# A change to a kernel

A Trainium2 kernel in raw Bass. Each change is traced through the code before it is run; then its result is given, and at the end why.

## The inputs

The reference program's inputs, by name, type and shape:

~~~text
L0_attn_x: float32 [4, 1024, 128]
L0_attn_w_q: float32 [128, 128]
L0_attn_w_k: float32 [128, 128]
L0_attn_w_v: float32 [128, 128]
L0_ffn_wg: float32 [128, 8]
L0_ffn_W: float32 [8, 128, 128]
L0_ffn_b: float32 [8, 128]
L1_attn_Wu: float32 [128, 128]
L1_attn_bu: float32 [128]
L1_attn_Wv: float32 [128, 128]
L1_attn_bv: float32 [128]
L1_attn_W1: float32 [64, 64]
L1_attn_b1: float32 [64]
L1_attn_W2: float32 [64, 64]
L1_attn_b2: float32 [64]
L1_attn_W3: float32 [64, 128]
L1_attn_b3: float32 [128]
L1_attn_Wo: float32 [128, 128]
L1_attn_bo: float32 [128]
L1_ffn_Wg: float32 [128, 8]
L1_ffn_W1: float32 [8, 128, 256]
L1_ffn_b1: float32 [8, 256]
L1_ffn_W2: float32 [8, 256, 128]
L1_ffn_b2: float32 [8, 128]
~~~

## The kernel

This version passes the check below. Parts that the changes do not touch are left out, as marked.

~~~python
from contextlib import ExitStack
import numpy as np
import concourse.bass as bass
from concourse import mybir
F32 = mybir.dt.float32
BF16 = mybir.dt.bfloat16
I32 = mybir.dt.int32
ALU = mybir.AluOpType
ACT = mybir.ActivationFunctionType
X = mybir.AxisListType.X
P = 128
D = 128
B, L = 4, 1024
T = B * L
NT = T // P
J = L // P
E = 8
CAP = T // E
H1 = 256
ROWW = D + 1
SLOTS0 = E * CAP
TILES0 = SLOTS0 // P
UNROLL = 8
TILES1 = -(-(2 * T // P + E - 1) // UNROLL) * UNROLL
SLOTS1 = TILES1 * P
FAR = 65536.0
FO = 64
# ... lines 28 to 36 left out
SCALE = float(D) ** -0.5
# ... lines 38 to 47 left out
def dft_matrices():
# ... lines 49 to 74 left out
    lay = lambda m: np.ascontiguousarray(m.transpose(2, 0, 1, 3).reshape(P, -1), np.float32)
    return lay(fw), lay(iv)
def rope_tables():
    theta = np.float32(10000.0 ** (-2.0 * (np.arange(D // 2) - 1.0) / D))
    ang = np.arange(L, dtype=np.float32)[:, None] * theta.astype(np.float32)[None, :]
# ... lines 80 to 82 left out
    return np.ascontiguousarray(np.stack([co, si], 1).reshape(P, -1), np.float32)
def position_table():
    pos = np.arange(L, dtype=np.float32)[:, None]
    div = np.exp(np.arange(0, FO, 2, dtype=np.float32) * np.float32(-(np.log(np.float32(10000.0)) / np.float32(FO))),
                 dtype=np.float64).astype(np.float32)
    ang = (pos * div.astype(np.float32)).astype(np.float32).astype(np.float64)
    pe = np.zeros((L, FO), np.float32)
# ... lines 90 to 92 left out
def constants():
    c = np.zeros((P, NCONST), np.float32)
    p = np.arange(P)
    put = lambda name, v: c.__setitem__((slice(None), slice(*CONST[name])), np.broadcast_to(v, (P, CONST[name][1] - CONST[name][0])))
    put("ident", np.eye(P))
# ... lines 98 to 103 left out
    t = np.arange(L, dtype=np.float32).reshape(J, P).T
    put("decay", 0.5 * np.exp(np.float32(-0.01) * t))
    put("minus_half", -0.5)
    put("tile_no", np.repeat(np.arange(TILES1), E))
    token = np.arange(T).reshape(NT, P).T
    c = c.view(np.int32)
    for name, v in (("token", token), ("token2", 2 * token), ("token2b", 2 * token + 1)):
        c[:, slice(*CONST[name])] = v
    return c.view(np.float32)
R0_REL, R0_OH, R0_CUM = 2, 6, 11
# ... lines 114 to 120 stand in the diff
GATES_AT = (27, 30, 31)
PARTS = (slice(0, 96), slice(32, 64), slice(64, 96), slice(64, 96))
# ... lines 123 to 130 stand in the diff
def turn(l, n):
    return 16 * (n // RING[l] + 1) + l * LAYER_TURNS
def projections_at(n):
# ... lines 134 to 147 left out
def conv_dve_at(n):
    return 1 if 0 <= n < HALF * N_BACK else 0
def conv_pe_at(n):
    if 0 <= n < 2 * NC - INV_BEFORE:
        return [("inv", INV_BEFORE + n)]
    for h in range(HALF):
        k = n - (N_BACK * (h + 1) + 1)
        if 0 <= k <= 4:
            return ([("yt", 4 * h + k)] if k < 4 else []) + ([("wo", 4 * h + k - 1)] if k else [])
# ... lines 157 to 163 stand in the diff
            return ctx.enter_context(nc.sbuf_tensor(name, shape, dt))
        def ps(name, shape):
            return ctx.enter_context(nc.psum_tensor(name, shape, F32))
        def sem(name):
            return ctx.enter_context(nc.semaphore(name))
        slots0 = nc.dram_tensor("slots0", (SLOTS0, ROWW), F32, kind="Internal").ap()
        slots1 = nc.dram_tensor("slots1", (SLOTS1, ROWW), F32, kind="Internal").ap()
        moe0 = nc.dram_tensor("moe0", (T, D), F32, kind="Internal").ap()
        moe1 = nc.dram_tensor("moe1", (2 * T, D), F32, kind="Internal").ap()
        xres = sb("xres", [P, NT, D])
        row = sb("row", [P, NT, ROWW])
        xT = sb("xT", [P, T])
        cst = sb("cst", [P, NCONST])
        identb = sb("identb", [P, P], BF16)
        beforeb = sb("beforeb", [P, P], BF16)
# ... lines 179 to 189 stand in the diff
        wo = sb("wo", [P, D])
        mats = sb("mats", [P, NC, 4, P])
        hspec = sb("hspec", [P, NC, 2, D])
        hspec0 = sb("hspec0", [P, 2, 2, D])
        stats = sb("stats", [P, NT, 6])
        mv = sb("mv", [P, NT, 2])
        rstd = sb("rstd", [P, NT])
        veps = sb("veps", [P, NT])
# ... lines 198 to 209 stand in the diff
        expl = sb("expl", [P, E, NT])
        oh1 = sb("oh1", [P, E, NT])
        oh2 = sb("oh2", [P, E, NT])
# ... lines 213 to 230 left out
        ecnt = sb("ecnt", [1, TILES1])
        expert = sb("expert", [1, TILES1], I32)
# ... lines 233 to 240 left out
        rope = part(2 * L, "p (a m) -> p a m", a=2)
# ... lines 242 to 246 left out
        rrec = part(NT)
        y0 = part(J * D, "p (j d) -> p j d", d=D)
        qk = [part(2 * L, "p (a m) -> p a m", a=2) for _ in range(2)]
# ... lines 250 to 257 stand in the diff
        filt_uv = hg[:, 0:4 * D].rearrange("p (s a w) -> p s a w", s=2, w=D)
        f1w, f2w = fw_small[0:FO, 0:FO], fw_small[0:FO, FO:2 * FO]
        f3w = fw_small[0:FO + 1, 2 * FO:2 * FO + D]
        f1b, f2b = fw_small[0:FO, 2 * FO + D:2 * FO + D + 1], fw_small[0:FO, 2 * FO + D + 1:2 * FO + D + 2]
        place[0] = 0
        uu = part(NT * D, "p (i d) -> p i d", d=D)
        vv = [part(J * W, "p (j w) -> p j w", w=W) for _ in range(HALF)]
# ... lines 265 to 269 left out
        pmf = part(8 * W)
        pm = pmf.rearrange("p (a j w) -> p a j w", a=2, w=W)
        prod = [[a.rearrange("p (a w) -> p a w", w=W) for a in pair] for pair in (
# ... lines 273 to 282 stand in the diff
        SB = [S[0][:, 0, :], S[0][:, 1, :], S[1][:, 0, :], S[1][:, 1, :]]
        TO = [TP[0][:, :], TP[1][:, :], O[0][:, :], O[1][:, :]]
        def col(name, shape=None, **kw):
# ... lines 286 to 293 left out
        ident = col("ident")
        x_loaded = [sem(f"x_loaded{g}") for g in range(B)]
        cst_loaded = sem("cst_loaded")
        w_a_loaded = sem("w_a_loaded")
        filt_loaded = sem("filt_loaded")
        fw_loaded = sem("fw_loaded")
# ... lines 300 to 306 stand in the diff
        casts_done = sem("casts_done")
        ones_done = sem("ones_done")
        ids_done = sem("ids_done")
# ... lines 310 to 328 left out
        rad_f = sem("rad_f")
# ... lines 330 to 350 left out
        xs_loaded = [sem(f"xs_loaded{m}") for m in range(RING[0])]
        sent_back = [sem(f"sent_back{m}") for m in range(RING[0])]
        e_t = [sem(f"e_t{l}") for l in range(2)]
# ... lines 354 to 360 stand in the diff
        y0_loaded = sem("y0_loaded")
        y0_used = sem("y0_used")
# ... lines 363 to 368 left out
        expert_ready = sem("expert_ready")
# ... lines 370 to 408 left out
        T_AT = {use: u for u, use in enumerate(T_USES)}
        O_AT = {use: u for u, use in enumerate(O_USES)}
        SECOND = [n for n in range(NT) if n % J >= 4]
        def t_bank(*use):
            return TP[T_AT[use] % 2]
        def o_bank(*use):
            return O[O_AT[use] % 2]
        def pt_full_at(n, c):
            return sum(use[0] == "p" for use in T_USES[:T_AT[("p", n, c)] + 1])
        def wait_emptied(eng, uses, u):
            if u < 2:
                return
            kind, n, *c = uses[u - 2]
            if kind == "p":
                eng.wait_ge(*((pt_dve, SECOND.index(n) + 1) if c[0] else (pt_act, n + 1)))
            else:
                if kind == "t":
                    n += 2 * B
                if kind == "h":
                    n = 4 * n + 3
                eng.wait_ge({"h": filt_v_done, "x": e_xT[0], "f": fs_free, "t": tr_free, "g": lg1_done, "o": o_done, "y": e_ys[0]}[kind], n + 1)
        C_USES = [("inv", v) for v in range(INV_BEFORE, 2 * NC)]
        for h in range(HALF):
            for q in range(4 * h, 4 * h + 4):
                C_USES += [("yt", q)] + ([("wo", q - 1)] if q > 4 * h else [])
            C_USES.append(("wo", 4 * h + 3))
        C_AT = {use: u for u, use in enumerate(C_USES)}
        def c_bank(*use):
            return SB[2 + C_AT[use] % 2]
        def wait_c_emptied(eng, *use):
            if C_AT[use] >= 2:
                kind, n = C_USES[C_AT[use] - 2]
                eng.wait_ge({"inv": b_free, "yt": yt_free, "wo": wo_done}[kind], n + 1)
# ... lines 442 to 448 left out
        for use in S_USES:
            slot = use[1] % 2 if use[0] == "s" else (use[1] + 1) % 2
            LAST_S[use] = seen.get(slot)
            seen[slot] = use
        def wait_sent_back(eng, l, n):
            eng.wait_ge(sent_back[n % RING[l]], turn(l, n))
        def wait_hidden(eng, n):
            eng.wait_ge(e_hd if n % 2 else e_ha, n // 2 + 1)
        def radix_forward(eng, steps, count, v, a, pm_, ej_, uv_):
            tt, stt = eng.tensor_tensor, eng.scalar_tensor_tensor
            def did(ins):
                ins.then_inc(steps, 1)
                count[0] += 1
                return count[0]
            def after(step):
                eng.wait_ge(steps, step)
# ... lines 465 to 522 left out
        def _(sp):
            xv = x_in.rearrange("b (j p) d -> b p j d", p=P)
            for g in range(B):
                sp.dma_start(xres[:, J * g:J * (g + 1), :], xv[g]).then_inc(x_loaded[g], 16)
                if g == 0:
                    sp.dma_start(cst[:, :], cst_in).then_inc(cst_loaded, 16)
                    sp.dma_start(wvg, wvg_in).then_inc(w_a_loaded, 16)
            sp.dma_start(mats[:, :, :, :], fw_in).then_inc(fw_loaded, 16)
            sp.dma_start(wqk, wqk_in).then_inc(rope_loaded, 16)
# ... lines 532 to 539 stand in the diff
                    sp.dma_start(dst[i * P:(i + 8) * P, :].rearrange("(i p) w -> p i w", p=P),
                                 xs[:, :, :]).then_inc(prefilled, 16)
# ... lines 542 to 564 stand in the diff
                if g:
                    sp.wait_ge(y0_used, J * g)
                sp.dma_start(y0, moe0[g * L:(g + 1) * L, :].rearrange("(j p) d -> p j d", p=P)).then_inc(y0_loaded, 16)
# ... lines 568 to 576 stand in the diff
            for q in range(NT // 4):
                sp.dma_start(moe_back[q], moe1[q * 1024:(q + 1) * 1024, :].rearrange(
                    "(i p k) d -> p i k d", p=P, k=2)).then_inc(back_loaded[q], 16)
            ov = out.rearrange("b (j p) d -> p (b j) d", p=P)
            for q in range(NT // 4):
                if q in POOL_SUMS:
                    sp.wait_ge(out_ready_pool, POOL_SUMS.index(q) + 1)
                else:
                    sp.wait_ge(out_ready, q - sum(r < q for r in POOL_SUMS) + 1)
                sp.dma_start(ov[:, 4 * q:4 * q + 4, :], xres[:, 4 * q:4 * q + 4, :]).then_inc(stored, 16)
            sp.wait_ge(stored, 16 * (NT // 4))
        @block.gpsimd
        def _(pool):
            pool.memset(xs[:, :, 0:D], 0.0).then_inc(fill_ready, 1)
            pool.memset(xs[:, :, D:ROWW].bitcast(I32), 1 << 24).then_inc(fill_ready, 1)
# ... lines 592 to 594 left out
            ids = row[:, :, D:ROWW].rearrange("p i w -> p (i w)").bitcast(I32)
# ... lines 596 to 602 left out
            def scatter_rows(dst, slots, bound, done, tiles=range(NT)):
                for i in tiles:
                    pool.indirect_dma_start(dst[:, :], bass.IndirectOffsetOnAxis(ap=slots[:, i:i + 1], axis=0),
                                            row[:, i, :], None, bounds_check=bound,
# ... lines 607 to 613 stand in the diff
                    ys[:, n % UNROLL, :], None, bounds_check=bound, oob_is_err=False).then_inc(sent_back[m], 16)
            n_pool = [0]
            def times_x_plus_x(t):
                for op in (ALU.mult, ALU.add):
                    pool.tensor_tensor(t[0:FO, :], t[0:FO, :], hx[0:FO, :], op).then_inc(f_pool, 1)
# ... lines 619 to 621 left out
            def filter_cubic(k):
                pool.wait_ge(f_act, 3 * k + 2)
                times_x_plus_x(ht)
            def filter_gelu(k):
                pool.wait_ge(f_act, 3 * k + 3)
                times_x_plus_x(hg)
# ... lines 628 to 639 left out
            scatter_rows(slots0, slot0, SLOTS0 - 1, sent0)
            for k in range(TILES0):
# ... lines 642 to 688 left out
        def _(act):
            act.dma_start(fw_small[0:FO + 1, :], fsmall_in).then_inc(filt_loaded, 16)
            act.dma_start(pe_sb[0:FO, :], pe_in).then_inc(filt_loaded, 16)
            act.wait_ge(cst_loaded, 16)
            for o, name in ((identb, "ident"), (beforeb, "before"), (maskb, "mask")):
                act.activation(o[:, :], col(name), ACT.Copy).then_inc(casts_done, 1)
            def take_transposes(k0):
                for u in range(2):
                    act.wait_ge(tr_full, k0 + u + 1)
                    act.activation(xT[:, 512 * ((k0 + u) % 8):512 * ((k0 + u) % 8) + 512], TP[u][:, :],
                                   ACT.Copy).then_inc(tr_free, 1)
            def take_values(g):
                take_transposes(2 * g)
                for u in range(4):
# ... lines 703 to 705 left out
                    pv = O[n % 2][:, 0:2 * VGW].rearrange("p (i w) -> p i w", w=VGW)
                    act.activation(vsb[:, i:i + 2, :], pv[:, :, 0:D], ACT.Copy)
                    act.activation(lg[:, :, i:i + 2].rearrange("p e i -> p i e"), pv[:, :, D:VGW],
                                   ACT.Copy).then_inc(vg_free, 1)
            def filter_layer(k):
                act.wait_ge(f_full, k + 1)
                act.activation(hx[0:FO, :], S[k][0:FO, :, :].rearrange("p a m -> p (a m)"), ACT.Identity,
                               bias=(f1b, f2b)[k], scale=(1.0, 0.5)[k]).then_inc(f_act, 1)
                act.wait_ge(f_act, 3 * k + 1)
                act.activation(ht[0:FO, :], hx[0:FO, :], ACT.Square, scale=float(np.sqrt(0.044715))).then_inc(f_act, 1)
            def filter_tanh(k):
                act.wait_ge(f_pool, 4 * k + 2)
                act.activation(hg[0:FO, :], ht[0:FO, :], ACT.Tanh, scale=float(np.sqrt(2 / np.pi))).then_inc(f_act, 1)
# ... lines 719 to 727 left out
            def filter_values():
                act.wait_ge(f_full, 3)
                for j in range(J):
                    act.activation(filt_v[:, j, :], t_bank("h", j // 4)[:, (j % 4) * D:(j % 4) * D + D], ACT.Copy,
                                   scale=col("decay")[:, j:j + 1]).then_inc(filt_v_done, 1)
            def filter_spectrum(u):
                act.wait_ge(fs_full, u + 1)
                act.activation(hspec[:, 2 * u:2 * u + 2, :, :].rearrange("p c a d -> p (c a d)"),
                               t_bank("f", u)[:, :], ACT.Copy).then_inc(fs_free, 1)
            def filter_class0():
                act.wait_ge(fs_free, 4)
                for a in range(2):
                    act.activation(hspec0[:, a, :, :], hspec[:, 0, a, :].unsqueeze(1).to_broadcast([P, 2, D]),
                                   ACT.Copy).then_inc(hspec_done, 1)
                act.wait_ge(hspec_done, 2)
# ... lines 743 to 749 stand in the diff
            def exp_rows(n):
                i = n % J
                act.wait_ge(bias_done, n + 1)
                if n >= 2:
                    act.wait_ge(pt_full, pt_full_at(n - 2, (i - 2) % J // 4))
                act.activation(prob[n % 2][:, 0:(i + 1) * P],
                               S[n % 2][:, :, :].rearrange("p a m -> p (a m)")[:, 0:(i + 1) * P], ACT.Exp,
                               bias=negmax[:, n:n + 1], scale=SCALE,
                               accum_out=rsum[:, n:n + 1]).then_inc(exp_done, 1)
            def take_pt(n):
# ... lines 760 to 763 left out
                act.activation(pT[n % 2][:, 0:k, :].rearrange("p j q -> p (j q)"), t_bank("p", n, 0)[:, 0:k * P],
                               ACT.Copy).then_inc(pt_act, 1)
            def norm_rows(g, third):
                act.wait_ge(nbias_done, g + 1)
                for i in range(J * g + 3 * third, J * g + min(3 * third + 3, J)):
                    act.activation(row[:, i, 0:D], xres[:, i, :], ACT.Identity, bias=nbias[:, i:i + 1],
                                   scale=rstd[:, i:i + 1]).then_inc(xn_done, 1)
            def take_gates(g):
                for u in (2 * g, 2 * g + 1):
                    act.wait_ge(tr_full, 2 * B + u + 1)
                    act.activation(xT[:, 512 * u:512 * u + 512], t_bank("t", u)[:, :], ACT.Copy).then_inc(tr_free, 1)
                act.wait_ge(g_full, g + 1)
                act.activation(lg[:, :, J * g:J * g + J].rearrange("p e i -> p i e"),
                               o_bank("g", g)[:, 0:J * E].rearrange("p (i e) -> p i e", e=E), ACT.Copy).then_inc(lg1_done, 1)
            exp_rows(0)
            for n in range(NT):
# ... lines 780 to 795 left out
                for e in expert0_at(n):
                    act.wait_ge(e_t[0], e + 1)
                    if e >= 2:
                        act.wait_ge(e_y[0], e - 1)
                    act.activation(xsT0[e % 2], t_bank("x", e)[:, :], ACT.Copy).then_inc(e_xT[0], 1)
            def take_projection(u):
# ... lines 802 to 805 left out
                act.activation(o, SB[u % 4].rearrange("p (t d) -> p t d", d=D), ACT.Copy).then_inc(uv_taken, 1)
# ... lines 807 to 817 left out
            def take_inverse(v):
                act.wait_ge(b_full, v + 1)
                act.activation(spec[v // NC][:, v % NC, :, :].rearrange("p a w -> p (a w)"),
                               TO[v % 4] if v < INV_BEFORE else c_bank("inv", v), ACT.Copy).then_inc(b_free, 1)
            def take_y(q):
                act.wait_ge(yt_full, q + 1)
# ... lines 824 to 858 stand in the diff
                        take_y(k)
            for q in range(NT // 4):
                act.wait_ge(back_loaded[q], 16)
                for t in range(4):
                    i = 4 * q + t
                    last = act.activation(moe_back[q][:, t, 1, :], moe_back[q][:, t, 1, :], ACT.Copy,
# ... lines 865 to 867 left out
        def _(pe):
            def mm(o, lhsT, rhs, start=True, stop=True):
                return pe.matmul(o, lhsT, rhs, start=start, stop=stop)
            def transpose_tokens(k):
                for u in range(2):
# ... lines 873 to 875 left out
                    for q in range(4):
                        i = 4 * (n % 8) + q
                        pe.wait_ge(xn_done, NT * (k // B) + i + 1)
                        last = pe.transpose(TP[u][:, q * P:(q + 1) * P], row[:, i, 0:D], ident)
                    last.then_inc(tr_full, 1)
            def values_and_gates(g):
                for u in range(4):
# ... lines 883 to 886 left out
                    for q in range(2):
                        i = 2 * n + q
                        last = mm(O[n % 2][:, q * VGW:(q + 1) * VGW], xT[:, i * P:(i + 1) * P], wvg)
                    last.then_inc(vg_full, 1)
            def routing_counts(k):
# ... lines 892 to 896 left out
                mm(O[0][:, 0:E * NT], beforeb[:, :], oh)
                mm(O[0][:, E * NT:2 * E * NT], onesb[:, :], oh).then_inc(rt_mm, 1)
            def filter_layer(k):
                if k:
                    pe.wait_ge(f_pool, 4 * k)
                if k < 2:
                    for h in range(2):
                        r = (pe_sb[0:FO, :], hg[0:FO, :])[k][:, 512 * h:512 * h + 512]
                        last = mm(S[k][0:FO, h, :], (f1w, f2w)[k], r)
                else:
                    pe.wait_ge(twos_done, 1)
                    for j in range(J):
                        if j % 4 == 0:
                            wait_emptied(pe, T_USES, T_AT[("h", j // 4)])
                        last = mm(t_bank("h", j // 4)[:, (j % 4) * P:(j % 4) * P + P], hg[0:FO + 1, j * P:(j + 1) * P], f3w)
# ... lines 912 to 917 left out
            def filter_spectrum(u):
                pe.wait_ge(fw_loaded, 16)
                pe.wait_ge(rad_f, RAD_F)
# ... lines 921 to 924 left out
            def project(b, h):
                for u in (2 * h, 2 * h + 1):
                    n = 4 * b + u
                    slot = S[(n + 1) % 2]
# ... lines 929 to 945 left out
            def wait_scores_bank(use):
                before = LAST_S[use]
                if before is not None:
                    kind, n = before
                    pe.wait_ge(*((rope_mul, 2 * n + 2) if kind == "pr" else (exp_done, n + 1)))
# ... lines 951 to 968 left out
            def gates(g):
# ... lines 970 to 975 left out
                pe.wait_ge(l1_w_loaded, 16 * N_L1W)
# ... lines 977 to 981 left out
            def expert0_rows(e):
                wait_emptied(pe, T_USES, T_AT[("x", e)])
                for t in range(GROUP):
                    k = GROUP * e + t
                    pe.wait_ge(xs_loaded[k % RING[0]], turn(0, k))
                    last = pe.transpose(t_bank("x", e)[:, t * P:(t + 1) * P], row_slots[0][k % RING[0]][:, 0:D], ident)
                last.then_inc(e_t[0], 1)
            def expert0_out(e):
                pe.wait_ge(moe0_w_loaded, 32)
                pe.wait_ge(e_xT[0], e + 1)
# ... lines 992 to 994 left out
                last.then_inc(e_y[0], 1)
# ... lines 996 to 1052 left out
            def forward(u):
                if u % NC == 0:
                    pe.wait_ge(rad, RAD_F * (u // NC + 1))
# ... lines 1056 to 1079 left out
            def transpose_y(q):
# ... lines 1081 to 1083 left out
                for t in range(4):
                    b, j = divmod(4 * q + t, J)
                    last = pe.transpose(c_bank("yt", q)[:, t * P:(t + 1) * P],
                                        vv[b // 2][:, j, (b % 2) * D:(b % 2 + 1) * D], ident)
                last.then_inc(yt_full, 1)
            def project_y(q):
                pe.wait_ge(yt_free, q + 1)
                wait_c_emptied(pe, "wo", q)
                for t in range(4):
                    i = 4 * q + t
                    o = c_bank("wo", q)[:, t * D:(t + 1) * D]
# ... lines 1095 to 1129 stand in the diff
            tt, stt, ts = dve.tensor_tensor, dve.scalar_tensor_tensor, dve.tensor_scalar
            def norm_stats(k):
                g = k % B
# ... lines 1133 to 1139 left out
            def norm_rows(k, a=0, n=J):
                g = k % B
                dve.wait_ge(rstd_done, J * k + a + n)
                for i in range(J * g + a, J * g + a + n):
                    ts(row[:, i, 0:D], xres[:, i, :], mv[:, i, 0:1], rstd[:, i:i + 1], ALU.subtract,
# ... lines 1145 to 1156 left out
            def best_expert(src, rel_out, top, onehot):
                rstep(dve.tensor_reduce(top[:, :], ei(src), X, ALU.max))
                rstep(tt(rel_out[:, :, :], src[:, :, :], over_e(top), ALU.subtract))
# ... lines 1160 to 1165 left out
            def earlier_tokens(k):
                dve.wait_ge(rt_mm, k + 1)
                before, total = O[0][:, 0:E * NT], O[0][:, E * NT:2 * E * NT]
# ... lines 1169 to 1248 left out
            dve.memset(hg[FO:FO + 1, :], 2.0).then_inc(twos_done, 1)
# ... lines 1250 to 1267 left out
            ts(slot0[:, :], best[:, :], FAR, None, ALU.add).then_inc(slot0_ready, 1)
            def rotate(b, h):
# ... lines 1270 to 1274 left out
                for u in (2 * h, 2 * h + 1):
# ... lines 1276 to 1280 left out
                    slot = S[(n + 1) % 2]
                    tt(qk[b % 2][:, u % 2, c], slot[:, 0, :], rope[:, 0, c], ALU.mult).then_inc(rope_mul, 1)
                    tt(rtmp[:, n % 2, :], slot[:, 1, :], rope[:, 1, c], ALU.mult).then_inc(rope_mul, 1)
# ... lines 1284 to 1286 left out
            def row_max(n):
# ... lines 1288 to 1292 left out
                ts(negmax[:, n:n + 1], negmax[:, n:n + 1], SCALE, None, ALU.mult).then_inc(bias_done, 1)
# ... lines 1294 to 1306 left out
            def expert0_bias(e):
# ... lines 1308 to 1310 left out
                dve.wait_ge(e_y[0], e + 1)
                tt(ys[:, GROUP * (e % 2):GROUP * (e % 2 + 1), :], o_bank("y", e)[:, :].rearrange("p (t d) -> p t d", d=D),
                   y0[:, e, :].unsqueeze(1).to_broadcast([P, GROUP, D]), ALU.add).then_inc(e_ys[0], 1)
# ... lines 1314 to 1328 left out
            for n in range(NT):
# ... lines 1330 to 1343 left out
                if 0 <= n - SPLIT_AT < 2 * len(PARTS) - 1 and (n - SPLIT_AT) % 2:
                    k = (n - SPLIT_AT + 1) // 2
                    dve.wait_ge(split_done, k)
                    tt(bias[PARTS[k], :], bias[PARTS[k], :], biasb[PARTS[k], :], ALU.subtract).then_inc(split_sub, 1)
# ... lines 1348 to 1390 left out
            rstep(ts(cnt_t[:, :], cnt_i[:, :], 7, None, ALU.arith_shift_right))
# ... lines 1392 to 1401 left out
            rstep(tt(ecmp[:, :, :], ctile[0:1, :].unsqueeze(1).to_broadcast([1, TILES1, E]),
                     cst[0:1, CONST["tile_no"][0]:CONST["tile_no"][1]].rearrange("p (n e) -> p n e", e=E), ALU.is_le))
            rstep(dve.tensor_reduce(ecnt[:, :], ecmp[:, :, :], X, ALU.add))
            ts(expert[:, :], ecnt[:, :], float(E - 1), None, ALU.min).then_inc(expert_ready, 1)
# ... lines 1406 to 1423 left out
            for _ in radix_forward(dve, rad, n_rad, vv[0], spec[0], pm, ej, uv):
# ... lines 1425 to 1428 left out
            for u in range(2 * NC):
                product(u)
                for _ in range(RADIX_PIECES):
                    next(second, None)
# ... lines 1433 to 1440 left out
                        yield
            def add_y(q):
# ... lines 1443 to 1475 stand in the diff
            for m, q in enumerate(q for q in range(NT // 4) if q not in POOL_SUMS):
                dve.wait_ge(back_loaded[q], 16)
# ... lines 1478 to 1485 left out
def kernel(**inputs):
# ... lines 1487 to 1492 left out
    args = {
# ... lines 1494 to 1499 left out
        "wqk": np.concatenate([wq.T, wq[swap].T, wk.T, wk[swap].T], 1),
        "wvg": np.concatenate([a["L0_attn_w_v"].T, a["L0_ffn_wg"]], 1),
        "w0": a["L0_ffn_W"].transpose(2, 0, 1),
        "b0": a["L0_ffn_b"],
        "fsmall": np.concatenate([
            np.pad(np.concatenate([a["L1_attn_W1"], a["L1_attn_W2"]], 1), ((0, 1), (0, 0))),
            np.concatenate([a["L1_attn_W3"], a["L1_attn_b3"][None]], 0),
            np.pad(np.stack([a["L1_attn_b1"], a["L1_attn_b2"]], 1), ((0, 1), (0, 0)))], 1),
        "wv": a["L1_attn_Wv"],
        "wu": a["L1_attn_Wu"],
# ... lines 1510 to 1519 stand in the diff
    for name, v in args.items():
        v = np.ascontiguousarray(v)
        arrays[f"in_{name}"] = v
        aps.append(nc.dram_tensor(f"in_{name}", v.shape, mybir.dt.from_np(v.dtype), kind="ExternalInput").ap())
    aps.append(nc.dram_tensor("out", (B, L, D), F32, kind="ExternalOutput").ap())
    two_layer_kernel(nc, *aps)
    return run_bass_kernel_spmd(nc, [arrays], core_ids=[0]).results[0]["out"]
~~~

## The check

Each version is built for the chip and then run in the instruction-level simulator with its race detector on. The run must end, and the outputs must be finite and agree with the reference within bounds. A version can fail by a data race, a semaphore race, a deadlock, NaN or inf, wrong values, a read of memory that it has not written, or a refusal by the build. The simulator fills memory that was never written with NaN and refuses most reads of bytes that still belong to an earlier tile.

## Change 1, to the kernel above

~~~diff
--- before.py
+++ after.py
@@ -114,7 +114,7 @@
 R1_REL, R1_M2, R1_OH, R1_CUM = 17, 22, 27, 33
 RAD_F = 22
 N_FILL = (TILES0 + TILES1 + NT) // 8
-N_L1W = 2 + E + 4
+N_L1W = 4
 FILT_RADIX_AT, FILT_DFT_AT = 3, 6
 SPLIT_AT = 9
 ROWS_AT = 22
@@ -123,8 +123,10 @@
 MOE0_FROM = 8
 GROUP = CAP // P
 ADD_AT = 21
-W_RING = 3
-W_COLS = H1 + 2 + 2 * D
+W_RING = 8
+W_COLS = H1 + 2 + 3 * D
+B1_AT, W2_AT, B2_AT = H1, H1 + 2, H1 + 2 + 2 * D
+PAIRS1 = TILES1 // 2
 RING = (16, 12)
 POOL_SUMS = (2, 5)
 LAYER_TURNS = 16 * TILES0 // RING[0]
@@ -157,7 +159,7 @@
     return []
 def two_layer_kernel(nc, x_in, cst_in, rope_in, fw_in, iv_in, pe_in, wqk_in, wvg_in, w0_in, b0_in,
                      fsmall_in, wv_in, wu_in, wg1_in, bvuo_in, wo_in,
-                      w1_in, b1_in, w2_in, b2_in, out):
+                      w12_in, out):
     ctx = ExitStack()
     with ctx:
         def sb(name, shape, dt=F32):
@@ -179,11 +181,11 @@
         maskb = sb("maskb", [P, P], BF16)
         onesb = sb("onesb", [P, P], BF16)
         w0 = sb("w0", [P, E, D])
-        b2 = sb("b2", [P, E, D])
         bias = sb("bias", [P, NBIAS])
         biasb = sb("biasb", [P, NBIAS], BF16)
         pickb = sb("pickb", [P, P], BF16)
-        w12 = sb("w12", [P, E, W_COLS])
+        ring = sb("ring", [P, W_RING * W_COLS])
+        w12r = ring[:, :].rearrange("p (n h) -> p n h", h=W_COLS)
         wv = sb("wv", [P, D])
         wu = sb("wu", [P, D])
         wg1 = sb("wg1", [P, E])
@@ -198,12 +200,11 @@
         nbias = veps
         xs = sb("xs", [P, UNROLL, ROWW])
         ys = sb("ys", [P, UNROLL, D])
-        xsT = sb("xsT", [P, 2, P])
-        hT = sb("hT", [P, 2, 2, P])
-        w12r = sb("w12r", [P, W_RING, W_COLS])
+        xsT = sb("xsT", [P, 2, 2 * P])
+        hT = sb("hT", [P, 2, 4, P])
         late = sb("late", [P, TILES1 * E])
         ecmp = late[0:1, :].rearrange("p (n e) -> p n e", e=E)
-        xsT0 = [hT[:, :, :, :].rearrange("p n f q -> p (n f q)"), late[:, 0:GROUP * P]]
+        xsT0 = [hT[:, 0, :, :].rearrange("p f q -> p (f q)"), late[:, 0:GROUP * P]]
         lg = sb("lg", [P, E, NT])
         rel = sb("rel", [P, E, NT])
         score = sb("score", [P, E, NT])
@@ -250,8 +251,8 @@
         rtmp = part(2 * 512, "p (a m) -> p a m", a=2)
         prob = [part(L) for _ in range(2)]
         pT = [part(L, "p (j q) -> p j q", q=P) for _ in range(2)]
-        hx, ht, hg, pe_sb = (w12[:, :, :].rearrange("p e h -> p (e h)")[:, n * L:(n + 1) * L] for n in range(4))
-        fw_small = w12r[:, :, :].rearrange("p n h -> p (n h)")[:, 0:2 * FO + D + 2]
+        hx, ht, hg, pe_sb = (ring[:, n * L:(n + 1) * L] for n in range(4))
+        fw_small = ring[:, 4 * L:4 * L + 2 * FO + D + 2]
         filt_v, filt_spec = ys, hspec
         filt_pm = hx.rearrange("p (a j w) -> p a j w", a=2, w=D)
         filt_ej = ht[:, 0:4 * D].rearrange("p (s x w) -> p s x w", s=2, w=D)
@@ -273,10 +274,10 @@
             (ys[:, 0:4, :].rearrange("p m d -> p (m d)"), ys[:, 4:8, :].rearrange("p m d -> p (m d)")), xsT0)]
         ej = part(4 * W, "p (s x w) -> p s x w", s=2, w=W)
         uv = part(4 * W, "p (s a w) -> p s a w", s=2, w=W)
-        w12r_rows = w12r[:, :, :].rearrange("p n h -> p (n h)")[:, 0:8 * ROWW].rearrange("p (n w) -> p n w", w=ROWW)
+        ring_rows = ring[:, 4 * L:4 * L + 8 * ROWW].rearrange("p (n w) -> p n w", w=ROWW)
         w0_rows = w0[:, :, :].rearrange("p e d -> p (e d)")[:, 0:4 * ROWW].rearrange("p (n w) -> p n w", w=ROWW)
         row_slots = [[xs[:, m, :] for m in range(UNROLL)] + [a[:, m, :] for m in range(RING[l] - UNROLL)]
-                     for l, a in enumerate((w12r_rows, w0_rows))]
+                     for l, a in enumerate((ring_rows, w0_rows))]
         S = [ps(f"psS{n}", [P, 2, 512]) for n in range(2)]
         TP = [ps(f"psT{n}", [P, 512]) for n in range(2)]
         O = [ps(f"psO{n}", [P, 512]) for n in range(2)]
@@ -300,7 +301,7 @@
         rope_loaded = sem("rope_loaded")
         moe0_w_loaded = sem("moe0_w_loaded")
         l1_w_loaded = sem("l1_w_loaded")
-        b2_loaded = sem("b2_loaded")
+        bias_loaded = sem("bias_loaded")
         iv_loaded = [sem(f"iv_loaded{c}") for c in range(NC)]
         fill_ready = sem("fill_ready")
         prefilled = sem("prefilled")
@@ -354,7 +355,7 @@
         e_xT = [sem(f"e_xT{l}") for l in range(2)]
         e_y = [sem(f"e_y{l}") for l in range(2)]
         e_ys = [sem(f"e_ys{l}") for l in range(2)]
-        e_w1 = sem("e_w1")
+        w_loaded = [sem(f"w_loaded{m}") for m in range(W_RING // 2)]
         e_h = sem("e_h")
         e_ha = sem("e_ha")
         e_hd = sem("e_hd")
@@ -532,8 +533,7 @@
             sp.dma_start(rope, rope_in).then_inc(rope_loaded, 16)
             sp.dma_start(w0[:, :, :], w0_in).then_inc(moe0_w_loaded, 16)
             sp.dma_start(y0.rearrange("p j d -> p (j d)"), b0_in.rearrange("e d -> (e d)").partition_broadcast(P)).then_inc(moe0_w_loaded, 16)
-            sp.dma_start(b2[:, :, :].rearrange("p e d -> p (e d)"), b2_in.rearrange("e d -> (e d)").partition_broadcast(P)).then_inc(b2_loaded, 16)
-            sp.dma_start(bias[:, :], bvuo_in.partition_broadcast(P)).then_inc(b2_loaded, 16)
+            sp.dma_start(bias[:, :], bvuo_in.partition_broadcast(P)).then_inc(bias_loaded, 16)
             sp.wait_ge(fill_ready, 2)
             for dst, n in ((slots0, TILES0), (slots1, TILES1)):
                 for i in range(0, n, 8):
@@ -542,23 +542,24 @@
             for i in range(0, NT, 8):
                 sp.dma_start(moe0[i * P:(i + 8) * P, :].rearrange("(i p) w -> p i w", p=P),
                              xs[:, :, 0:D]).then_inc(prefilled, 16)
-            def expert_rows(l, src, n_tiles):
-                for m, slot in enumerate(row_slots[l]):
-                    sp.dma_start(slot, src[m * P:(m + 1) * P, :]).then_inc(xs_loaded[m], 16)
-                with sp.Fori(1, n_tiles // RING[l]) as it:
-                    for m, slot in enumerate(row_slots[l]):
-                        sp.wait_ge(sent_back[m], it * 16 + l * LAYER_TURNS)
-                        n = it * RING[l] + m
-                        sp.dma_start(slot, src[bass.ds(n * P, P), :]).then_inc(xs_loaded[m], 16)
-            sp.wait_ge(rad_f, RAD_F)
-            for a, b in ((w12[:, :, 0:H1], w1_in.rearrange("e d h -> d e h")), (w12[:, :, H1:H1 + 2], b1_in),
-                         (w12[:, :, H1 + 2:W_COLS].rearrange("p e (f o) -> p e f o", f=2), w2_in.rearrange("e (f p) o -> p e f o", p=P)),
-                         (wv[:, :], wv_in), (wu[:, :], wu_in), (wg1[:, :], wg1_in), (wo[:, :], wo_in)):
-                for e in (range(E) if b.ndim == 4 else [None]):
-                    sp.dma_start(a if e is None else a[:, e], b if e is None else b[:, e]).then_inc(l1_w_loaded, 16)
+            def load_rows(l, src, n):
+                m = n % RING[l]
+                if n >= RING[l]:
+                    wait_sent_back(sp, l, n - RING[l])
+                sp.dma_start(row_slots[l][m], src[n * P:(n + 1) * P, :]).then_inc(xs_loaded[m], 16)
+            def load_weights(n):
+                if n >= W_RING:
+                    sp.wait_ge(e_ys[1], (n - W_RING) // 2 + 1)
+                e = sp.value_load(expert[0:1, n:n + 1], min_val=0, max_val=E - 1)
+                sp.dma_start(w12r[:, n % W_RING, :],
+                             w12_in[bass.ds(e, 1), :, :].rearrange("e p h -> p (e h)")).then_inc(w_loaded[n // 2 % (W_RING // 2)], 16)
+            for a, b in ((wv, wv_in), (wu, wu_in), (wg1, wg1_in), (wo, wo_in)):
+                sp.dma_start(a[:, :], b).then_inc(l1_w_loaded, 16)
             sp.wait_ge(prefilled, 16 * N_FILL)
             sp.wait_ge(sent0, 16 * NT)
-            expert_rows(0, slots0, TILES0)
+            sp.wait_ge(rad_f, RAD_F)
+            for n in range(TILES0):
+                load_rows(0, slots0, n)
             for m in range(RING[0]):
                 sp.wait_ge(sent_back[m], LAYER_TURNS)
             for g in range(B):
@@ -568,9 +569,18 @@
             for c in range(NC):
                 sp.wait_ge(x_full, NC + c + 1)
                 sp.dma_start(mats[:, c, :, :], iv_in[:, c * 4 * P:(c + 1) * 4 * P]).then_inc(iv_loaded[c], 16)
+            sp.wait_ge(expert_ready, 1)
+            for n in range(W_RING):
+                load_weights(n)
             for s in sent1:
                 sp.wait_ge(s, 16 * NT // 2)
-            expert_rows(1, slots1, TILES1)
+            for n in range(RING[1]):
+                load_rows(1, slots1, n)
+            for n in range(TILES1):
+                if n + W_RING < TILES1:
+                    load_weights(n + W_RING)
+                if n + RING[1] < TILES1:
+                    load_rows(1, slots1, n + RING[1])
             for m in range(RING[1]):
                 sp.wait_ge(sent_back[m], LAYER_TURNS + 16 * (TILES1 // RING[1]))
             sp.wait_ge(wo_done, NT // 4)
@@ -607,7 +617,7 @@
                                             oob_is_err=False).then_inc(done, 16)
             def send_back(l, n, dst, bound):
                 m = n % RING[l]
-                pool.wait_ge(e_ys[l], n + 1 if l else n // GROUP + 1)
+                pool.wait_ge(e_ys[l], n // 2 + 1 if l else n // GROUP + 1)
                 pool.wait_ge(xs_loaded[m], turn(l, n))
                 pool.indirect_dma_start(
                     dst[:, :], bass.IndirectOffsetOnAxis(ap=row_slots[l][m][:, D:ROWW].bitcast(I32), axis=0),
@@ -743,7 +753,7 @@
                 act.activation(hspec0[0:1, 1, :, :], hspec0[0:1, 1, :, :], ACT.Copy, scale=0.0).then_inc(hspec_done, 1)
                 act.activation(hspec0[0:1, 0, 1, :], hspec[0:1, 0, 1, :], ACT.Copy).then_inc(hspec_done, 1)
             def split_bias(k):
-                act.wait_ge(b2_loaded, 32)
+                act.wait_ge(bias_loaded, 16)
                 if k:
                     act.wait_ge(split_sub, k)
                 act.activation(biasb[PARTS[k], :], bias[PARTS[k], :], ACT.Copy).then_inc(split_done, 1)
@@ -824,35 +834,28 @@
                 act.activation(yT[:, 512 * q:512 * q + 512], c_bank("yt", q), ACT.Copy).then_inc(yt_free, 1)
             for v in range(INV_BEFORE):
                 take_inverse(v)
-            def copy_weights(n):
-                e = act.value_load(expert[0:1, n:n + 1], min_val=0, max_val=E - 1)
-                if n >= W_RING:
-                    act.wait_ge(e_y[1], n - W_RING + 1)
-                act.activation(w12r[:, n % W_RING, :], w12[:, bass.ds(e, 1), :].rearrange("p e h -> p (e h)"),
-                               ACT.Copy).then_inc(e_w1, 1)
-            def take_rows(n):
-                act.wait_ge(e_t[1], n + 1)
-                if n >= 2:
-                    act.wait_ge(e_h, n - 1)
-                act.activation(xsT[:, n % 2, :], TP[n % 2][:, 0:P], ACT.Copy).then_inc(e_xT[1], 1)
-            def hidden(n):
-                act.wait_ge(e_h, n + 1)
-                if n >= 2:
-                    act.wait_ge(e_y[1], n - 1)
-                for f in range(2):
-                    last = act.activation(hT[:, n % 2, f, :], S[0][:, n % 2, f * P:(f + 1) * P], ACT.Relu,
-                                          bias=w12r[:, n % W_RING, H1 + f:H1 + f + 1])
+            def take_rows(p):
+                act.wait_ge(e_t[1], p + 1)
+                if p >= 2:
+                    act.wait_ge(e_h, p - 1)
+                act.activation(xsT[:, p % 2, :], TP[p % 2][:, 0:2 * P], ACT.Copy).then_inc(e_xT[1], 1)
+            def hidden(p):
+                act.wait_ge(e_h, p + 1)
+                if p >= 2:
+                    act.wait_ge(e_y[1], p - 1)
+                for t in range(2):
+                    m = (2 * p + t) % W_RING
+                    for f in range(2):
+                        last = act.activation(hT[:, p % 2, 2 * t + f, :], S[0][:, p % 2, (2 * t + f) * P:(2 * t + f + 1) * P],
+                                              ACT.Relu, bias=w12r[:, m, B1_AT + f:B1_AT + f + 1])
                 last.then_inc(e_ha, 1)
-            act.wait_ge(expert_ready, 1)
             act.wait_ge(y_ready, 2 * NC)
-            for n in range(-2, TILES1):
-                if n + 2 < TILES1:
-                    copy_weights(n + 2)
-                if 0 <= n + 2 < TILES1:
-                    take_rows(n + 2)
-                if 0 <= n + 1 < TILES1 and n % 2:
-                    hidden(n + 1)
-                for kind, k in conv_pe_at(n):
+            for p in range(-2, PAIRS1):
+                if p + 2 < PAIRS1:
+                    take_rows(p + 2)
+                if 0 <= p + 1 < PAIRS1 and p % 2:
+                    hidden(p + 1)
+                for kind, k in conv_pe_at(2 * p) + conv_pe_at(2 * p + 1):
                     if kind == "inv":
                         take_inverse(k)
                     if kind == "yt":
@@ -1095,35 +1098,43 @@
                     mm(o, pickb[0:96, :], biasb[0:96, BO_AT:BO_AT + D], stop=False)
                     last = mm(o, yT[:, i * P:(i + 1) * P], wo[:, :], start=False)
                 last.then_inc(wo_full, 1)
-            def expert_rows(n):
-                pe.wait_ge(xs_loaded[n % RING[1]], turn(1, n))
-                if n >= 2:
-                    pe.wait_ge(e_xT[1], n - 1)
-                pe.transpose(TP[n % 2][:, 0:P], row_slots[1][n % RING[1]][:, 0:D], ident).then_inc(e_t[1], 1)
-            def expert_hidden(n):
-                pe.wait_ge(e_xT[1], n + 1)
-                pe.wait_ge(e_w1, n + 1)
-                if n >= 2:
-                    wait_hidden(pe, n - 2)
-                for f in range(2):
-                    last = mm(S[0][:, n % 2, f * P:(f + 1) * P], w12r[:, n % W_RING, f * P:(f + 1) * P], xsT[:, n % 2, :])
+            def expert_rows(p):
+                if p >= 2:
+                    pe.wait_ge(e_xT[1], p - 1)
+                for t in range(2):
+                    n = 2 * p + t
+                    pe.wait_ge(xs_loaded[n % RING[1]], turn(1, n))
+                    last = pe.transpose(TP[p % 2][:, t * P:(t + 1) * P], row_slots[1][n % RING[1]][:, 0:D], ident)
+                last.then_inc(e_t[1], 1)
+            def expert_hidden(p):
+                pe.wait_ge(e_xT[1], p + 1)
+                if p >= 2:
+                    wait_hidden(pe, p - 2)
+                pe.wait_ge(w_loaded[p % (W_RING // 2)], 32 * (2 * p // W_RING + 1))
+                for t in range(2):
+                    n = 2 * p + t
+                    for f in range(2):
+                        last = mm(S[0][:, p % 2, (2 * t + f) * P:(2 * t + f + 1) * P],
+                                  w12r[:, n % W_RING, f * P:(f + 1) * P], xsT[:, p % 2, t * P:(t + 1) * P])
                 last.then_inc(e_h, 1)
-            def expert_out(n):
-                we = w12r[:, n % W_RING, H1 + 2:W_COLS]
-                if n >= 2:
-                    pe.wait_ge(e_ys[1], n - 1)
-                wait_hidden(pe, n)
-                mm(O[n % 2][:, 0:D], hT[:, n % 2, 0, :], we[:, 0:D], stop=False)
-                mm(O[n % 2][:, 0:D], hT[:, n % 2, 1, :], we[:, D:2 * D], start=False).then_inc(e_y[1], 1)
-            pe.wait_ge(expert_ready, 1)
-            for n in range(-2, TILES1):
-                if n + 2 < TILES1:
-                    expert_rows(n + 2)
-                if 0 <= n + 1 < TILES1:
-                    expert_hidden(n + 1)
-                if 0 <= n:
-                    expert_out(n)
-                for kind, k in conv_pe_at(n):
+            def expert_out(p):
+                if p >= 2:
+                    pe.wait_ge(e_ys[1], p - 1)
+                wait_hidden(pe, p)
+                for t in range(2):
+                    we = w12r[:, (2 * p + t) % W_RING, W2_AT:B2_AT]
+                    o = O[p % 2][:, t * D:(t + 1) * D]
+                    mm(o, hT[:, p % 2, 2 * t, :], we[:, 0:D], stop=False)
+                    last = mm(o, hT[:, p % 2, 2 * t + 1, :], we[:, D:2 * D], start=False)
+                last.then_inc(e_y[1], 1)
+            for p in range(-2, PAIRS1):
+                if p + 2 < PAIRS1:
+                    expert_rows(p + 2)
+                if 0 <= p + 1 < PAIRS1:
+                    expert_hidden(p + 1)
+                if 0 <= p:
+                    expert_out(p)
+                for kind, k in conv_pe_at(2 * p) + conv_pe_at(2 * p + 1):
                     {"inv": inverse, "yt": transpose_y, "wo": project_y}[kind](k)
         @block.vector
         def _(dve):
@@ -1443,33 +1454,34 @@
                 dve.wait_ge(wo_full, q + 1)
                 r_ = xres[:, 4 * q:4 * q + 4, :]
                 tt(r_, c_bank("wo", q).rearrange("p (t d) -> p t d", d=D), r_, ALU.add).then_inc(wo_done, 1)
-            def expert1_hidden(n):
-                dve.wait_ge(e_h, n + 1)
-                if n >= 2:
-                    dve.wait_ge(e_y[1], n - 1)
-                for f in range(2):
-                    last = ts(hT[:, n % 2, f, :], S[0][:, n % 2, f * P:(f + 1) * P],
-                              w12r[:, n % W_RING, H1 + f:H1 + f + 1], 0.0, ALU.add, ALU.max)
+            def expert1_hidden(p):
+                dve.wait_ge(e_h, p + 1)
+                if p >= 2:
+                    dve.wait_ge(e_y[1], p - 1)
+                for t in range(2):
+                    m = (2 * p + t) % W_RING
+                    for f in range(2):
+                        last = ts(hT[:, p % 2, 2 * t + f, :], S[0][:, p % 2, (2 * t + f) * P:(2 * t + f + 1) * P],
+                                  w12r[:, m, B1_AT + f:B1_AT + f + 1], 0.0, ALU.add, ALU.max)
                 last.then_inc(e_hd, 1)
-            def expert1_out(n):
-                m = n % UNROLL
-                e = dve.value_load(expert[0:1, n:n + 1], min_val=0, max_val=E - 1)
-                if n >= UNROLL:
-                    wait_sent_back(dve, 1, n - UNROLL)
-                dve.wait_ge(e_y[1], n + 1)
-                tt(ys[:, m, :], O[n % 2][:, 0:D], b2[:, bass.ds(e, 1), :].rearrange("p e d -> p (e d)"),
-                   ALU.add).then_inc(e_ys[1], 1)
-            dve.wait_ge(expert_ready, 1)
-            dve.wait_ge(b2_loaded, 32)
+            def expert1_out(p):
+                m, w = 2 * p % UNROLL, 2 * p % W_RING
+                for n in (2 * p, 2 * p + 1):
+                    if n >= UNROLL:
+                        wait_sent_back(dve, 1, n - UNROLL)
+                dve.wait_ge(e_y[1], p + 1)
+                tt(ys[:, m:m + 2, :], O[p % 2][:, 0:2 * D].rearrange("p (t d) -> p t d", d=D),
+                   w12r[:, w:w + 2, B2_AT:W_COLS], ALU.add).then_inc(e_ys[1], 1)
             back = convolution_back()
-            for n in range(-1, TILES1):
-                if n + 1 < TILES1 and not n % 2:
-                    expert1_hidden(n + 1)
-                if n >= 0:
-                    expert1_out(n)
-                for _ in range(conv_dve_at(n)):
-                    next(back)
-                for kind, k in conv_pe_at(n):
+            for p in range(-1, PAIRS1):
+                if p + 1 < PAIRS1 and p % 2 == 0:
+                    expert1_hidden(p + 1)
+                if p >= 0:
+                    expert1_out(p)
+                for n in (2 * p, 2 * p + 1):
+                    for _ in range(conv_dve_at(n)):
+                        next(back)
+                for kind, k in conv_pe_at(2 * p) + conv_pe_at(2 * p + 1):
                     if kind == "wo":
                         add_y(k)
             assert next(back, None) is None
@@ -1510,10 +1522,11 @@
         "wg1": a["L1_ffn_Wg"],
         "bvuo": np.concatenate([a["L1_attn_bv"], a["L1_attn_bu"], a["L1_attn_bo"]]),
         "wo": a["L1_attn_Wo"],
-        "w1": a["L1_ffn_W1"],
-        "b1": a["L1_ffn_b1"].reshape(E, 2, P).transpose(2, 0, 1),
-        "w2": a["L1_ffn_W2"],
-        "b2": a["L1_ffn_b2"],
+        "w12": np.concatenate([
+            a["L1_ffn_W1"],
+            a["L1_ffn_b1"].reshape(E, 2, P).transpose(0, 2, 1),
+            a["L1_ffn_W2"].reshape(E, 2, P, D).transpose(0, 2, 1, 3).reshape(E, P, 2 * D),
+            np.broadcast_to(a["L1_ffn_b2"][:, None, :], (E, P, D))], 2),
     }
     nc = bacc.Bacc("TRN2", target_bir_lowering=False, num_devices=1)
     arrays, aps = {}, []
~~~

### Trace

1. Hunks in order.
 - `N_L1W` goes from 14 to 4. `W_RING` goes from 3 to 8 and `W_COLS` from 514 to 642; the offsets `B1_AT, W2_AT, B2_AT` and `PAIRS1` are new.
 - The four weight inputs become `w12_in`. `b2`, `w12` and the old `w12r` become `ring`, with `w12r` a view of it. `xsT` and `hT` double. `hx, ht, hg, pe_sb`, `fw_small` and `ring_rows` become slices of `ring`.
 - `b2_loaded` becomes `bias_loaded`, and `e_w1` becomes four `w_loaded`.
 - SP: the row loops are unrolled, expert weights come straight from DRAM, and the `rad_f` wait moves.
 - Pool: `send_back` waits on `e_ys[1]` per pair.
 - ACT, PE and DVE: layer 1 runs over pairs, and three `expert_ready` waits and the weight copies go.
 - Host: `w12` is packed.

2. Sizes. `TILES1`: 2*32+7 = 71, rounded up to 72, so `PAIRS1` = 36. `ring` is 8*642 = 5136 words. `pe_sb` ends at 4096, `fw_small` at 4096+258 = 4354, and `ring_rows` at 4096+8*129 = 5128. All fit. Bytes per partition removed: 16448+6168+4096 = 26712. Added: 20544+1024+2048 = 23616. The total shrinks. `hT[:, 0, :, :]` is 4*128 = 512 words, what `xsT0` needs for `GROUP` = 4.

3. Host packing: W1 (8,128,256), b1 (8,128,2), W2 (8,128,256) with f outside o, b2 (8,128,128). Axis 2 sums to 642. b1 sits at 256, W2 at 258, b2 at 514, which match `B1_AT, W2_AT, B2_AT`. The dict ends `bvuo, wo, w12`, in the signature's order. The four l1 loads give 64 = `16 * N_L1W`, and the single bias load matches `bias_loaded, 16`.

4. Can the early overwrite of `ring` hit live data? `load_rows(0, 8..15)` writes words 4096 to 5127, over `fw_small`; `sp.wait_ge(rad_f, RAD_F)` still stands ahead of it, and the radix needs the filter values that `fw_small` made. `wv, wu, wg1, wo` no longer wait for `rad_f`, but they are their own `sb` tensors. `load_weights(0..7)` covers all of `ring`: SP has by then waited `sent_back[m]` at 32 for all 16 layer-0 slots. That follows `e_ys[0]`, hence the transposes, and the Pool reads of the slot indices. SP has also waited `x_full` up to 2*NC, an increment whose line is left out but which by its name comes from a later PE product. The old version wrote over `hg` sooner, so this order is tighter.

5. Does SP read `expert` before it is written? `sp.wait_ge(expert_ready, 1)` precedes the first `value_load`. The other engines no longer read `expert`, so their dropped waits guard nothing of it.

6. Weight semaphores. Pair p uses slots 2p%8 and +1, and `w_loaded[p % 4]`. p=0: 32 on sem 0; p=3: 32 on sem 3; p=4: `32 * (8 // 8 + 1)` = 64; p=35: 70//8 = 8, so 288, and sem 3 has had pairs 3, 7, ..., 35, nine times 32. Could a later load's partial increments meet an earlier wait? `load_weights(8)` waits `e_ys[1]` ≥ 1, which follows PE's wait at pair 0. Each threshold is the whole sum issued so far.

7. Is a weight slot still read when refilled? `load_weights(9)`: (9-8)//2+1 = 1, so pair 0's DVE bias add is complete. That add waited `e_y`, so both PE products are done; they waited for the hidden step, so the b1 reads are done too. `load_weights(71)` waits for 63//2+1 = 32, pair 31, the holder of slot 7. Closed.

8. Rows. `turn(1, n)` = 16*(n//12+1)+32; for n=12, SP waits `sent_back[0]` ≥ 48 and PE then waits `xs_loaded[0]` ≥ 64. Layer 0 left both at 32. Last, n=71: 128, equal to the closing wait 32+16*6. Pool: n=0 and 1 want `e_ys[1]` ≥ 1, n=71 wants 36.

9. Pair buffers. `TP[p%2]`: PE waits `e_xT[1]` ≥ p-1, so pair p-2 is copied. `xsT`: ACT waits `e_h` ≥ p-1. `S[0][:, p%2, :]` has 512 fp32 columns, one bank; `wait_hidden(pe, p - 2)` frees it. `hT`: `e_y[1]` ≥ p-1. `O[p%2]`: `e_ys[1]` ≥ p-1. ACT runs `hidden` for pairs 0, 2, ..., 34 (p odd) and DVE for 1, 3, ..., 35, as `wait_hidden` expects. `ys` slots 2p%8 and +1 wait for tiles 8 earlier.

10. PSUM accumulation: the two `O` groups share a bank, and `first_mm` clears the whole bank's bits. Group t=0 finishes both matmuls before t=1 starts, so no partial sum is lost; the cleared bits leave data in place, as the skill's PSUM page states. The four hidden products are single matmuls. DVE's add has one PSUM input and one SBUF input, both from partition 0.

11. First uses of PSUM after the inverses. `TO` holds `TP` and `O`, read by `take_inverse`. `O` and `S[0]` are first written after `e_ha` or `e_xT[1]`, which ACT raises after those reads. `TP[0]` and `TP[1]` are first written by `expert_rows(0)` and (1); PE's lines around the early inverses are left out. The dropped `expert_ready` could not order this: DVE raises it ahead of the convolution whose results ACT reads there. The change therefore removes no order here. `hT` slot 0, aliased by `prod`, is first written by ACT after `y_ready, 2 * NC`.

12. Deadlock? At PE pair p, `expert_rows(p+2)` needs row 2p+5, which SP loads at trip n=2p-7 after `sent_back` of that tile, pair p-4. `expert_hidden(p+1)` needs weights 2p+3, trip n=2p-5, after `e_ys` ≥ p-2. DVE's out for those pairs needs PE outputs already issued and, by `wait_sent_back(dve, 1, n - UNROLL)`, Pool's send-back of the tiles 8 earlier. SP's own order asks for the same or older pairs. Last: weights stop at n=63, rows at n=59.

13. Convolution work in pairs. DVE now takes both back steps before `add_y`. PE in one pair may issue yt q, wo q-1, yt q+1, wo q; wo q wants `wo_done` ≥ q from DVE's `add_y(q-1)` in the same pair. DVE reaches it after `expert1_out(p)`, whose `e_y` PE raised before its convolution work. yt q+1 waits for ACT's `take_y(q)`, first in ACT's list. The back steps' own waits are left out; steps in pair p call on inverses PE and ACT issue in that pair or earlier. Negative n yields empty lists and zero steps, and n up to 71 covers all steps.

14. Operand form: `w12_in[bass.ds(e, 1), :, :].rearrange("e p h -> p (e h)")` merges a size-1 dim of stride 128*642 with a contiguous one. Nothing printed settles how the builder treats it, but a size-1 dim addresses no extra element, and the register offset is like the old `bass.ds(n * P, P)`. Rows are 642 contiguous words on 128 partitions.

15. Weighing: no printed line gives a fault. The riskiest access is the DMA refill of `w12r` under three readers, closed by `sp.wait_ge(e_ys[1], (n - W_RING) // 2 + 1)`. Residual doubt lies in the merged size-1 dim and the unseen back steps. The forecast is that the version passes.

Verdict before the run: it passes the check (chance of passing: 84 in 100).

### Result

The version passed the check. It also gave the right result on a Trainium2 chip.

## Why change 1 passed

A near version failed with a data race:

~~~text
PsumBankConflict: PSUM bank conflict (core 0): Activation READ(psS0) and the earlier PE WRITE(psS0) both use PSUM bank 0, partitions 0-31, and nothing orders them: the earlier instruction is PE instruction #888 and engine Activation is only synchronized with PE instructions through #886.
Prior Instruction I-4571 :  PE Matmult out=[dt.float32@psS0_set+384:[[1024, 128], [1, 128]]] in=[dt.float32@xsT_set+128:[[512, 128], [1, 128]], dt.float32@ring_set+770:[[5136, 128], [1, 128]]] start_tensor_calc=True stop_tensor_calc=True tile_size=(128, 128) tile_position=(0, 0)  update:S[e_h]++1
[cut]
~~~

From that version to this one (the hunks that bear on the fault; 2 others are left out):

~~~diff
--- before.py
+++ after.py
@@ -836,14 +838,15 @@
                 act.wait_ge(e_t[1], p + 1)
                 if p >= 2:
-                    act.wait_ge(e_h, 2 * (p - 1))
+                    act.wait_ge(e_h, p - 1)
                 act.activation(xsT[:, p % 2, :], TP[p % 2][:, 0:2 * P], ACT.Copy).then_inc(e_xT[1], 1)
             def hidden(p):
-                act.wait_ge(e_h, 2 * p + 1)
+                act.wait_ge(e_h, p + 1)
                 if p >= 2:
                     act.wait_ge(e_y[1], p - 1)
-                m = 2 * p % W_RING
-                for f in range(2):
-                    last = act.activation(hT[:, p % 2, f, :], S[0][:, p % 2, f * P:(f + 1) * P], ACT.Relu,
-                                          bias=w12r[:, m, B1_AT + f:B1_AT + f + 1])
+                for t in range(2):
+                    m = (2 * p + t) % W_RING
+                    for f in range(2):
+                        last = act.activation(hT[:, p % 2, 2 * t + f, :], S[0][:, p % 2, (2 * t + f) * P:(2 * t + f + 1) * P],
+                                              ACT.Relu, bias=w12r[:, m, B1_AT + f:B1_AT + f + 1])
                 last.then_inc(e_ha, 1)
             act.wait_ge(y_ready, 2 * NC)
@@ -851,5 +854,5 @@
                 if p + 2 < PAIRS1:
                     take_rows(p + 2)
-                if 0 <= p + 1 < PAIRS1:
+                if 0 <= p + 1 < PAIRS1 and p % 2:
                     hidden(p + 1)
                 for kind, k in conv_pe_at(2 * p) + conv_pe_at(2 * p + 1):
@@ -1115,11 +1117,11 @@
                         last = mm(S[0][:, p % 2, (2 * t + f) * P:(2 * t + f + 1) * P],
                                   w12r[:, n % W_RING, f * P:(f + 1) * P], xsT[:, p % 2, t * P:(t + 1) * P])
-                    last.then_inc(e_h, 1)
+                last.then_inc(e_h, 1)
             def expert_out(p):
                 if p >= 2:
                     pe.wait_ge(e_ys[1], p - 1)
+                wait_hidden(pe, p)
                 for t in range(2):
                     we = w12r[:, (2 * p + t) % W_RING, W2_AT:B2_AT]
-                    pe.wait_ge(e_hd if t else e_ha, p + 1)
                     o = O[p % 2][:, t * D:(t + 1) * D]
                     mm(o, hT[:, p % 2, 2 * t, :], we[:, 0:D], stop=False)
@@ -1454,11 +1456,12 @@
                 tt(r_, c_bank("wo", q).rearrange("p (t d) -> p t d", d=D), r_, ALU.add).then_inc(wo_done, 1)
             def expert1_hidden(p):
-                dve.wait_ge(e_h, 2 * p + 2)
+                dve.wait_ge(e_h, p + 1)
                 if p >= 2:
                     dve.wait_ge(e_y[1], p - 1)
-                m = (2 * p + 1) % W_RING
-                for f in range(2):
-                    last = ts(hT[:, p % 2, 2 + f, :], S[0][:, p % 2, (2 + f) * P:(3 + f) * P],
-                              w12r[:, m, B1_AT + f:B1_AT + f + 1], 0.0, ALU.add, ALU.max)
+                for t in range(2):
+                    m = (2 * p + t) % W_RING
+                    for f in range(2):
+                        last = ts(hT[:, p % 2, 2 * t + f, :], S[0][:, p % 2, (2 * t + f) * P:(2 * t + f + 1) * P],
+                                  w12r[:, m, B1_AT + f:B1_AT + f + 1], 0.0, ALU.add, ALU.max)
                 last.then_inc(e_hd, 1)
             def expert1_out(p):
@@ -1472,5 +1475,5 @@
             back = convolution_back()
             for p in range(-1, PAIRS1):
-                if p + 1 < PAIRS1:
+                if p + 1 < PAIRS1 and p % 2 == 0:
                     expert1_hidden(p + 1)
                 if p >= 0:
~~~

The bank at stake is `S[0][:, p % 2, :]`. The four hidden products of a pair fill 512 fp32 columns, which is one PSUM bank, and the halves `t` = 0 and `t` = 1 share it. A reader must therefore start only after all four, not after the half it needs.

The near version had `last.then_inc(e_h, 1)` inside the `t` loop, and ACT waited `e_h` at `2 * p + 1`, so ACT could read half 0 while PE wrote half 1. The message fits: the unordered PE write is at psS0+384 (`t` = 1, `f` = 1), its weights are at ring word 770 = 642 + 128 (slot 1), and ACT was synchronized only through #886, against #888. The ACT read's address is cut, but the near version's ACT loop reads only columns `f * P:(f + 1) * P`, which is half 0.

Here the increment stands after the loop and both readers wait `p + 1`, so the increment follows the fourth product. ACT takes even pairs and DVE odd ones, so they read different banks. In the near version both took halves of every pair's bank with no printed wait between them; the message does not report that collision.

The rule, from the Trainium skill's PSUM page and the message, is that conflicts go by bank and quadrant, not by address. The version passed on the simulator and gave the right result on the chip.

The trace in hindsight. Step 9 decided the case: it names one bank per pair, the release by `wait_hidden(pe, p - 2)`, and the even and odd split between ACT and DVE. It did not quote `last.then_inc(e_h, 1)` or its place after the `t` loop, which is what keeps readers off a half-written bank, and step 15 ranked the `w12r` refill as riskier.

Steps 4, 11 and 13 rested partly on left-out lines: the `x_full` increment, PE's early inverses, and the back steps' waits, the last bridged by a guess. Step 14 left open how the builder takes the merged size-1 dim. The result settles that the build accepts that operand and that these orders held in the checked run.

To carry over. When several matmuls of a batch share one PSUM bank and different engines drain it, check that the semaphore is raised after the last write to the bank, and that two draining engines work on different banks at any one time.
